# A change to a kernel

A Trainium2 kernel in raw Bass. Each change is traced through the code before it is run; then its result is given, and at the end why.

## The inputs

From the reference program:

~~~python
kernel_name = 'mk_dlrm_tower_d1_rec_r8_1ddd2b'
~~~

The reference program's inputs, by name, type and shape:

~~~text
dense_ctx: float32 [512, 16]
ids: int32 [512, 39]
tbl_0: float32 [1000, 16]
tbl_1: float32 [1250, 16]
tbl_2: float32 [1250, 16]
tbl_3: float32 [12500, 16]
tbl_4: float32 [125000, 16]
tbl_5: float32 [12500, 16]
tbl_6: float32 [1250, 16]
tbl_7: float32 [125000, 16]
tbl_8: float32 [1250, 16]
tbl_9: float32 [12500, 16]
tbl_10: float32 [1000, 16]
tbl_11: float32 [12500, 16]
tbl_12: float32 [1250, 16]
tbl_13: float32 [12500, 16]
tbl_14: float32 [1250, 16]
tbl_15: float32 [12500, 16]
tbl_16: float32 [125000, 16]
tbl_17: float32 [12500, 16]
tbl_18: float32 [125000, 16]
tbl_19: float32 [12500, 16]
tbl_20: float32 [125000, 16]
tbl_21: float32 [1000, 16]
tbl_22: float32 [12500, 16]
tbl_23: float32 [12500, 16]
tbl_24: float32 [1250, 16]
tbl_25: float32 [1000, 16]
tbl_26: float32 [125000, 16]
tbl_27: float32 [1250, 16]
tbl_28: float32 [125000, 16]
tbl_29: float32 [12500, 16]
tbl_30: float32 [1000, 16]
tbl_31: float32 [1250, 16]
tbl_32: float32 [1000, 16]
tbl_33: float32 [1250, 16]
tbl_34: float32 [125000, 16]
tbl_35: float32 [1000, 16]
tbl_36: float32 [1000, 16]
tbl_37: float32 [1250, 16]
tbl_38: float32 [1250, 16]
W_top1: float32 [400, 512]
b_top1: float32 [512]
W_top2: float32 [512, 256]
b_top2: float32 [256]
W_top3: float32 [256, 1]
L0_rec_f0: float32 [1521, 128]
L0_rec_f1: float32 [4992, 128]
L0_rec_f2: float32 [4992, 128]
~~~

## The kernel

This version passes the check below.

~~~python
import concourse.bass as bass
from concourse import mybir
from contextlib import ExitStack
F0, D, MAPS = 39, 16, 128
B, CB, SB = 512, 32, 8
CHUNKS = B // CB
COLS = CB * D
SUBS = CB // SB
BT, PER_BT = 128, 128 // CB
PAIR, PAIRS = 2 * CB, B // (2 * CB)
PARTS = 3
FH, XH = (F0 + 1) // 2, 64
SHIFTS = (F0 + 1) // 2
T0 = (SHIFTS + 2) // 3
T0_ROWS = [min(3, SHIFTS - 3 * t) * F0 for t in range(T0)]
FG = (F0 + 3) // 4
FG_ROWS = [32 * min(4, F0 - 4 * i) for i in range(FG)]
GG = MAPS // 32
HALVES = 2 * FG
RING = 4
H1, H2 = 512, 256
POOL_LO = [(0, 1, 3, 4, 6, 7, 9, 10, 12, 13, 15, 16, 18, 19), (1, 3, 5, 8, 10, 12, 14, 16, 18),
           (0, 1, 3, 4, 6, 7, 9, 10, 12, 13, 15, 16, 18, 19), (1, 3, 5, 8, 10, 12, 14, 16, 18)]
GATHER_STEPS = 24
AHEAD_Z, AHEAD_POOL, AHEAD_DVE = 3, 2, 1
PAIR_AT = (0, 1, 3, 4, 5, 7, 8)
X1_AT = (1, 3, 4, 5, 7, 8, 9)
TURN_AT, TURNED_AT, S_AT, S_COPY_AT = ([base + 2 * s for s in range(SUBS)] for base in (1, 2, 3, 4))
OUT2_AT, H1_AT, H2_AT, Y_AT = (11, 12, 13), 15, 17, 19
SPLIT_AT = (5, 6, 7, 8)
X0_TURN_AT = (10, 12)
SEL_A = 0
SEL_B = SEL_A + 3 * F0
SEL_F = SEL_B + T0 * 3 * F0
SEL_3 = SEL_F + FG * 128
IDB = SEL_3 + F0 + 1
SEL_COLS = IDB + 128
def dlrm_tower(nc, dense_t, ids, first_rows, tables, w0a, w0b, w1, w2, wt1, wt1d, wt2, wt3, bt1, bt2, sel, eye_mask, y):
    fp32, bf16, f32r, i32 = mybir.dt.float32, mybir.dt.bfloat16, mybir.dt.float32r, mybir.dt.int32
    ALU, ACT, AX = mybir.AluOpType, mybir.ActivationFunctionType, mybir.AxisListType
    with ExitStack() as ctx:
        def sb(name, shape, dt=fp32):
            return ctx.enter_context(nc.sbuf_tensor(name, shape, dt))
        def bank(name):
            return ctx.enter_context(nc.psum_tensor(name, [128, 512], fp32))
        def sem(name):
            return ctx.enter_context(nc.semaphore(name))
        sel_sb = sb("sel_sb", [128, SEL_COLS], bf16)
        sel_a = sel_sb[:, SEL_A:SEL_A + 3 * F0]
        eye_sb = sb("eye_sb", [128, 128 + SB])
        eye = eye_sb[:, 0:128]
        mask = eye_sb[:, 128:128 + SB]
        w0_sb = sb("w0_sb", [3 * F0, T0, MAPS])
        w1_hi = sb("w1_hi", [128, FG * GG, MAPS], f32r)
        w1_lo = sb("w1_lo", [128, FG * GG, MAPS], f32r)
        w2_sb = sb("w2_sb", [128, F0, MAPS])
        wt1_sb = sb("wt1_sb", [128, 3, H1])
        wt1d_sb = sb("wt1d_sb", [D, H1])
        wt2_sb = sb("wt2_sb", [128, H1 // 128, H2])
        wt3_sb = sb("wt3_sb", [128, H2 // 128])
        bt1_sb = sb("bt1_sb", [128, H1 // 128])
        bt2_sb = sb("bt2_sb", [128, H2 // 128])
        dense_sb = sb("dense_sb", [D, B])
        ids_sb = sb("ids_sb", [128, PAIRS, FH], i32)
        first_rows_sb = sb("first_rows_sb", [128, 1, FH], i32)
        ids_now = sb("ids_now", [128, 1, FH], i32)
        e_sb = sb("e_sb", [128, FH, D])
        e_rest = sb("e_rest", [128, D, FH])
        e_parts = sb("e_parts", [128, D, XH], bf16)
        x0t = sb("x0t", [128, 4, COLS], bf16)
        a_sb = sb("a_sb", [3 * F0, COLS])
        z0_sb = sb("z0_sb", [3 * F0, COLS])
        x1_sb = sb("x1_sb", [128, 2, COLS])
        x1_rep = sb("x1_rep", [128, 2, GG, COLS])
        z_sb = sb("z_sb", [128, RING, 2, COLS])
        z_hi = sb("z_hi", [128, RING, 2, COLS], f32r)
        z_lo = sb("z_lo", [128, RING, 2, COLS], f32r)
        x2_sb = sb("x2_sb", [128, COLS])
        x2t_sb = sb("x2t_sb", [128, 2, 128 + F0 + 1])
        diag_sb = sb("diag_sb", [128, 2, SB, F0 + 1])
        s_sb = sb("s_sb", [128, FG * GG, BT])
        out0 = sb("out0", [128, BT])
        out2 = sb("out2", [128, BT])
        h1_sb = sb("h1_sb", [128, H1 // 128, BT])
        h2_sb = sb("h2_sb", [128, H2 // 128, BT])
        y_sb = sb("y_sb", [1, B])
        w0_raw = z_sb[0:3 * F0, :, :, :].rearrange("p r j c -> p (r j c)")
        w0a_raw = w0_raw[:, 0:T0 * MAPS].rearrange("p (t m) -> p t m", t=T0)
        w0b_raw = w0_raw[:, T0 * MAPS:2 * T0 * MAPS].rearrange("p (t m) -> p t m", t=T0)
        rep_ps = [bank("rep_ps0"), bank("rep_ps1")]
        pair_ps = bank("pair_ps")
        x1_ps = bank("x1_ps")
        x2_ps = [bank("x2_ps0"), bank("x2_ps1")]
        turn_ps = bank("turn_ps")
        s_ps = bank("s_ps")
        first_banks = [pair_ps, s_ps, x2_ps[0], x2_ps[1]]
        consts_in = sem("consts_in")
        ids_in = sem("ids_in")
        w0_in = sem("w0_in")
        w1_in = sem("w1_in")
        late_in = sem("late_in")
        ids_moved = sem("ids_moved")
        e_in = sem("e_in")
        e_step = sem("e_step")
        e_split = sem("e_split")
        turned = sem("turned")
        x0t_ready = sem("x0t_ready")
        w0_ready = sem("w0_ready")
        w1_hi_ready = sem("w1_hi_ready")
        w1_lo_ready = sem("w1_lo_ready")
        pads_ready = sem("pads_ready")
        a_done = sem("a_done")
        a_ready = sem("a_ready")
        pair_done = sem("pair_done")
        z0_ready = sem("z0_ready")
        x1_done = sem("x1_done")
        x1_ready = sem("x1_ready")
        x1_spread = [[sem(f"x1_spread{p}{jp}") for jp in range(2)] for p in range(2)]
        rep_done = sem("rep_done")
        z_ready = sem("z_ready")
        z_hi_ready = sem("z_hi_ready")
        z_lo_pool = sem("z_lo_pool")
        z_lo_dve = sem("z_lo_dve")
        l1_done = sem("l1_done")
        x2_ready = sem("x2_ready")
        sum0_done = sem("sum0_done")
        x2t_done = sem("x2t_done")
        x2t_ready = sem("x2t_ready")
        diag_ready = sem("diag_ready")
        s_done = sem("s_done")
        s_ready = sem("s_ready")
        out2_done = sem("out2_done")
        out2_ready = sem("out2_ready")
        h1_done = sem("h1_done")
        h1_ready = sem("h1_ready")
        h2_done = sem("h2_done")
        h2_ready = sem("h2_ready")
        y_done = sem("y_done")
        y_ready = sem("y_ready")
        y_stored = sem("y_stored")
        def on_pool(n):
            return n % HALVES in POOL_LO[n // HALVES % PER_BT]
        per_tile = {pool_has: sum(on_pool(n) == pool_has for n in range(HALVES * PER_BT)) for pool_has in (True, False)}
        def wait_z_lo(eng, t, n):
            mine = on_pool(n)
            whole = n // (HALVES * PER_BT)
            count = per_tile[mine] * whole + sum(on_pool(i) == mine for i in range(n - whole * HALVES * PER_BT + 1))
            eng.wait_ge(z_lo_pool if mine else z_lo_dve, per_tile[mine] * t + count)
        LATE = 8
        SPREADS = 16 * 2 * 4
        def exists(t, k):
            return not isinstance(t, int) or 0 <= 4 * t + k < CHUNKS
        def slots(eng, one, first=None):
            one(0, -2)
            if first:
                first()
            one(0, -1)
            one(0, 0)
            with eng.Fori(0, B // BT - 1) as t:
                for k in range(1, PER_BT + 1):
                    one(t, k)
            for k in range(1, PER_BT + 1):
                one(B // BT - 1, k)
        block = ctx.enter_context(nc.Block())
        @block.sync
        def _(sp):
            sp.dma_start(sel_sb[:, :], sel.bitcast(bf16)).then_inc(consts_in, 16)
            sp.dma_start(eye_sb[:, :], eye_mask).then_inc(consts_in, 16)
            sp.dma_start(w0a_raw, w0a).then_inc(w0_in, 16)
            sp.dma_start(w0b_raw, w0b).then_inc(w0_in, 16)
            sp.dma_start(s_sb[:, :, :], w1).then_inc(w1_in, 16)
            sp.dma_start(w2_sb[:, :, :], w2).then_inc(late_in, 16)
            sp.dma_start(wt1_sb[:, :, :], wt1).then_inc(late_in, 16)
            sp.dma_start(wt1d_sb[:, :], wt1d).then_inc(late_in, 16)
            sp.dma_start(wt2_sb[:, :, :], wt2).then_inc(late_in, 16)
            sp.dma_start(wt3_sb[:, :], wt3).then_inc(late_in, 16)
            sp.dma_start(bt1_sb[:, :], bt1).then_inc(late_in, 16)
            sp.dma_start(bt2_sb[:, :], bt2).then_inc(late_in, 16)
            sp.dma_start(dense_sb[:, :], dense_t).then_inc(late_in, 16)
            def slot(t, k):
                n = k + 1
                if exists(t, n):
                    sp.wait_ge(x1_ready, 4 * t + n + 1)
                    for j in range(GG):
                        for r in range(4):
                            sp.dma_start(x1_rep[32 * r:32 * r + 32, n % 2, j, :],
                                         x1_sb[32 * j:32 * j + 32, n % 2, :]).then_inc(x1_spread[n % 2][j // 2], 16)
            slots(sp, slot)
            sp.wait_ge(y_ready, B // BT)
            sp.dma_start(y, y_sb[:, :]).then_inc(y_stored, 16)
            sp.wait_ge(y_stored, 16)
        @block.gpsimd
        def _(pool):
            pool.dma_start(ids_sb[:, :, :], ids).then_inc(ids_in, 16)
            pool.dma_start(first_rows_sb[:, :, :], first_rows).then_inc(ids_in, 16)
            nc.gpsimd.memset(e_sb[:, FH - 1, :], 0.0).then_inc(pads_ready, 1)
            nc.gpsimd.memset(e_parts[:, :, PARTS * FH:], 0.0).then_inc(pads_ready, 1)
            for half in range(2):
                nc.gpsimd.memset(x2t_sb[:, half, 128 + F0:], 1.0).then_inc(pads_ready, 1)
            pool.wait_ge(ids_in, 32)
            def gather(pair, step):
                if step == 0:
                    if not isinstance(pair, int) or pair > 0:
                        pool.wait_ge(e_split, pair)
                    nc.gpsimd.tensor_tensor(ids_now[:, :, :], ids_sb[:, bass.ds(pair, 1), :],
                                            first_rows_sb[:, :, :], ALU.add).then_inc(ids_moved, 1)
                    return
                for i in range(FH * (step - 1) // (GATHER_STEPS - 1), FH * step // (GATHER_STEPS - 1)):
                    rows = 128 if FH + i < F0 else XH
                    pool.indirect_dma_start(
                        out=e_sb[0:rows, i, :], out_offset=None, in_=tables,
                        in_offset=bass.IndirectOffsetOnAxis(ap=ids_now[0:rows, 0, i:i + 1], axis=0)).then_inc(e_in, 16)
            gather(0, 0)
            pool.wait_ge(pads_ready, 4)
            pool.wait_ge(ids_moved, 1)
            for step in range(1, GATHER_STEPS):
                gather(0, step)
            def slot(t, k):
                for h in range(HALVES):
                    if k % 2 == 1 and h == 1 and exists(t, k + 3):
                        pool.wait_ge(ids_moved, 2 * t + (k + 3) // 2 + 1)
                    if h in S_AT and exists(t, k - 1):
                        s = S_AT.index(h)
                        pool.wait_ge(x2t_ready, SUBS * 4 * t + SUBS * (k - 1) + s + 1)
                        nc.gpsimd.tensor_tensor(
                            diag_sb[:, s % 2, :, :],
                            x2t_sb[:, s % 2, 128:].rearrange("p (a f) -> p a f", a=1).broadcast_to([128, SB, F0 + 1]),
                            mask.rearrange("p (b a) -> p b a", a=1).broadcast_to([128, SB, F0 + 1]),
                            ALU.mult).then_inc(diag_ready, 1)
                    n = HALVES * k + h + AHEAD_POOL
                    if exists(t, k + (h + AHEAD_POOL) // HALVES) and on_pool(n):
                        pool.wait_ge(z_hi_ready, HALVES * 4 * t + n + 1)
                        if not isinstance(t, int) or HALVES * 4 * t + n >= RING:
                            pool.wait_ge(l1_done, HALVES * 4 * t + n + 1 - RING)
                        nc.gpsimd.tensor_tensor(z_lo[:, n % RING, :, :], z_sb[:, n % RING, :, :],
                                                z_hi[:, n % RING, :, :].bitcast(fp32),
                                                ALU.subtract).then_inc(z_lo_pool, 1)
                    if k % 2 == 1 and exists(t, k + 3):
                        gather(2 * t + (k + 3) // 2, h)
                    if k % 2 == 0 and k > -2 and h < GATHER_STEPS - HALVES and exists(t, k + 2):
                        gather(2 * t + (k + 2) // 2, HALVES + h)
            slots(pool, slot)
        @block.scalar
        def _(act):
            act.wait_ge(w1_in, 16)
            nc.scalar.activation(w1_hi[:, :, :], s_sb[:, :, :], ACT.Copy).then_inc(w1_hi_ready, 1)
            def slot(t, k):
                for h in range(HALVES):
                    if h == 0 and exists(t, k - 1):
                        act.wait_ge(l1_done, HALVES * 4 * t + HALVES * k)
                        nc.scalar.activation(x2_sb[:, :], x2_ps[(k - 1) % 2][:, :], ACT.Copy).then_inc(x2_ready, 1)
                    if h in TURNED_AT and exists(t, k - 1):
                        s = TURNED_AT.index(h)
                        act.wait_ge(x2t_done, SUBS * 4 * t + SUBS * (k - 1) + s + 1)
                        nc.scalar.activation(x2t_sb[:, s % 2, 0:128 + F0], turn_ps[:, 0:128 + F0], ACT.Copy)\
                            .then_inc(x2t_ready, 1)
                    if h in S_COPY_AT and exists(t, k - 1):
                        s = S_COPY_AT.index(h)
                        act.wait_ge(s_done, SUBS * 4 * t + SUBS * (k - 1) + s + 1)
                        at = (k - 1) % PER_BT * CB + s * SB
                        nc.scalar.activation(s_sb[:, 0:F0 + 1, at:at + SB].rearrange("p f b -> p b f"),
                                             s_ps[:, 0:SB * (F0 + 1)].rearrange("p (b f) -> p b f", b=SB),
                                             ACT.Copy).then_inc(s_ready, 1)
                    if h == X1_AT[-1] and exists(t, k + 1):
                        act.wait_ge(x1_done, 4 * t + k + 2)
                        if not isinstance(t, int) or 4 * t + k + 1 >= 2:
                            for jp in range(2):
                                act.wait_ge(x1_spread[(k + 1) % 2][jp], SPREADS * (2 * t) + SPREADS * ((k + 1) // 2))
                            act.wait_ge(sum0_done, 4 * t + k)
                        nc.scalar.activation(x1_sb[:, (k + 1) % 2, :], x1_ps[:, :], ACT.Copy).then_inc(x1_ready, 1)
                    if k % 2 == 0 and h - 1 in X0_TURN_AT and exists(t, k + 2):
                        part = X0_TURN_AT.index(h - 1)
                        act.wait_ge(turned, 4 * t + k + 2 + part + 1)
                        for q in range(2):
                            last = nc.scalar.activation(
                                x0t[:, (k + 2 + q) % 4, :].rearrange("p (s d b) -> p d s b", s=SUBS, d=D)
                                [:, D // 2 * part:D // 2 * (part + 1), :, :],
                                turn_ps[:, :].rearrange("p (d q s b) -> p d q s b", d=D // 2, q=2, s=SUBS)
                                [:, :, q, :, :], ACT.Copy)
                        last.then_inc(x0t_ready, 1)
                    if h == 19 and exists(t, k + 2):
                        act.wait_ge(a_done, 4 * t + k + 3)
                        nc.scalar.activation(a_sb[:, :], pair_ps[0:3 * F0, :], ACT.Copy).then_inc(a_ready, 1)
                    if k == PER_BT and h == OUT2_AT[-1] + 1:
                        act.wait_ge(out2_done, t + 1)
                        nc.scalar.activation(out2[:, :], s_ps[:, 0:BT], ACT.Copy).then_inc(out2_ready, 1)
                    if k == PER_BT and h == H1_AT + 1:
                        act.wait_ge(late_in, 16 * LATE)
                        act.wait_ge(h1_done, t + 1)
                        for m in range(H1 // 128):
                            last = nc.scalar.activation(h1_sb[:, m, :], turn_ps[:, m * BT:(m + 1) * BT], ACT.Relu,
                                                        bias=bt1_sb[:, m:m + 1])
                        last.then_inc(h1_ready, 1)
                    if k == PER_BT and h == H2_AT + 1:
                        act.wait_ge(h2_done, t + 1)
                        for m in range(H2 // 128):
                            last = nc.scalar.activation(h2_sb[:, m, :], s_ps[:, m * BT:(m + 1) * BT], ACT.Relu,
                                                        bias=bt2_sb[:, m:m + 1])
                        last.then_inc(h2_ready, 1)
                    n = HALVES * k + h + AHEAD_Z
                    if exists(t, k + (h + AHEAD_Z) // HALVES):
                        act.wait_ge(z_ready, HALVES * 4 * t + n + 1)
                        if not isinstance(t, int) or HALVES * 4 * t + n >= RING:
                            act.wait_ge(l1_done, HALVES * 4 * t + n + 1 - RING)
                        nc.scalar.activation(z_hi[:, n % RING, :, :], z_sb[:, n % RING, :, :],
                                             ACT.Copy).then_inc(z_hi_ready, 1)
                if k == PER_BT:
                    act.wait_ge(y_done, t + 1)
                    row = t * BT if isinstance(t, int) else act.snap(t * BT)
                    nc.scalar.activation(y_sb[:, bass.ds(row, BT)], turn_ps[0:1, 0:BT], ACT.Copy).then_inc(y_ready, 1)
            slots(act, slot)
        @block.vector
        def _(dve):
            dve.wait_ge(w0_in, 32)
            nc.vector.tensor_tensor(w0_sb[:, :, :], w0a_raw, w0b_raw, ALU.add).then_inc(w0_ready, 1)
            dve.wait_ge(w1_hi_ready, 1)
            nc.vector.tensor_tensor(w1_lo[:, :, :], s_sb[:, :, :], w1_hi[:, :, :].bitcast(fp32),
                                    ALU.subtract).then_inc(w1_lo_ready, 1)
            e_df = e_sb[:, :, :].rearrange("p f d -> p d f")
            def split(pair, step):
                def part(i):
                    return e_parts[:, :, FH * i:FH * (i + 1)]
                if step == 0:
                    dve.wait_ge(e_in, 16 * FH * pair + 16 * FH)
                    if not isinstance(pair, int) or pair > 0:
                        dve.wait_ge(turned, 2 * pair)
                    nc.vector.tensor_copy(part(0), e_df).then_inc(e_step, 1)
                    dve.wait_ge(e_step, 3 * pair + 1)
                if step == 1:
                    nc.vector.tensor_tensor(e_rest[:, :, :], e_df, part(0), ALU.subtract).then_inc(e_step, 1)
                    dve.wait_ge(e_step, 3 * pair + 2)
                if step == 2:
                    nc.vector.tensor_copy(part(1), e_rest[:, :, :]).then_inc(e_step, 1)
                    dve.wait_ge(e_step, 3 * pair + 3)
                if step == 3:
                    nc.vector.tensor_tensor(part(2), e_rest[:, :, :], part(1), ALU.subtract).then_inc(e_split, 1)
            dve.wait_ge(pads_ready, 4)
            for step in range(4):
                split(0, step)
            def slot(t, k):
                for h in range(HALVES):
                    if exists(t, k + (h + AHEAD_Z) // HALVES):
                        n = HALVES * k + h + AHEAD_Z
                        i, jp = n % HALVES // 2, n % 2
                        dve.wait_ge(rep_done, FG * 4 * t + n // 2 + 1)
                        if n % HALVES < 2:
                            at = k + 1
                            dve.wait_ge(x1_spread[at % 2][jp], SPREADS * (2 * t) + SPREADS * (at // 2 + 1))
                        if not isinstance(t, int) or HALVES * 4 * t + n >= RING:
                            dve.wait_ge(z_hi_ready, HALVES * 4 * t + n + 1 - RING)
                            wait_z_lo(dve, t, n - RING)
                        nc.vector.tensor_tensor(
                            z_sb[:, n % RING, :, :],
                            rep_ps[n // 2 % 2][:, :].rearrange("p (a c) -> p a c", a=1).broadcast_to([128, 2, COLS]),
                            x1_rep[:, n // HALVES % 2, 2 * jp:2 * jp + 2, :],
                            ALU.mult).then_inc(z_ready, 1)
                    if h in PAIR_AT and k != -1 and exists(t, k + 1):
                        i = PAIR_AT.index(h)
                        rows = T0_ROWS[i]
                        dve.wait_ge(pair_done, T0 * 4 * t + T0 * (k + 1) + i + 1)
                        nc.vector.tensor_tensor(z0_sb[0:rows, :], pair_ps[0:rows, :], a_sb[0:rows, :],
                                                ALU.mult).then_inc(z0_ready, 1)
                    n = HALVES * k + h + AHEAD_DVE
                    if exists(t, k + (h + AHEAD_DVE) // HALVES) and not on_pool(n):
                        dve.wait_ge(z_hi_ready, HALVES * 4 * t + n + 1)
                        if not isinstance(t, int) or HALVES * 4 * t + n >= RING:
                            dve.wait_ge(l1_done, HALVES * 4 * t + n + 1 - RING)
                        nc.vector.tensor_tensor(z_lo[:, n % RING, :, :], z_sb[:, n % RING, :, :],
                                                z_hi[:, n % RING, :, :].bitcast(fp32),
                                                ALU.subtract).then_inc(z_lo_dve, 1)
                    if h == 3 and exists(t, k - 1):
                        at = (k - 1) % PER_BT * CB
                        dve.wait_ge(x1_ready, 4 * t + k)
                        nc.vector.tensor_reduce(
                            out0[:, at:at + CB].rearrange("p (s b) -> p s b", s=SUBS),
                            x1_sb[:, (k - 1) % 2, :].rearrange("p (s d b) -> p s b d", s=SUBS, d=D),
                            axis=AX.X, op=ALU.add).then_inc(sum0_done, 1)
                    if k % 2 == 0 and k > -2 and h in SPLIT_AT and exists(t, k + 2):
                        split(2 * t + (k + 2) // 2, SPLIT_AT.index(h))
            def first_pairs():
                dve.wait_ge(w0_ready, 1)
                dve.wait_ge(a_ready, 1)
                for i, rows in enumerate(T0_ROWS):
                    dve.wait_ge(pair_done, i + 1)
                    nc.vector.tensor_tensor(z_sb[0:rows, i // 2, i % 2, :], first_banks[i % 4][0:rows, :],
                                            a_sb[0:rows, :], ALU.mult).then_inc(z0_ready, 1)
            slots(dve, slot, first_pairs)
        @block.tensor
        def _(pe):
            pe.wait_ge(consts_in, 32)
            def slot(t, k):
                for h in range(HALVES):
                    i = h // 2
                    turns_x0 = k % 2 == 0 and h in X0_TURN_AT and exists(t, k + 2)
                    if turns_x0 and h == X0_TURN_AT[0]:
                        pe.wait_ge(e_split, 2 * t + (k + 2) // 2 + 1)
                        if exists(t, k - 1):
                            pe.wait_ge(x2t_ready, SUBS * 4 * t + SUBS * k)
                    if turns_x0 and h == X0_TURN_AT[1]:
                        pe.wait_ge(x0t_ready, 4 * t + k + 3)
                    if h % 2 == 0 and exists(t, k + (i + 2) // FG):
                        g = FG * k + i + 2
                        at = (k + (i + 2) // FG) % 4
                        f = (i + 2) % FG
                        if g % FG == 0:
                            pe.wait_ge(x0t_ready, 4 * t + 2 * ((k + 1) // 2 + 1))
                        if not isinstance(t, int) or FG * 4 * t + g >= 2:
                            pe.wait_ge(z_ready, HALVES * 4 * t + 2 * (g - 1))
                        nc.tensor.matmul(rep_ps[g % 2][:, :], sel_sb[:, SEL_F + 128 * f:SEL_F + 128 * (f + 1)],
                                         x0t[:, at, :], start=True, stop=True).then_inc(rep_done, 1)
                    if h in X1_AT and k != -1 and exists(t, k + 1):
                        q = X1_AT.index(h)
                        rows = T0_ROWS[q]
                        pe.wait_ge(z0_ready, T0 * 4 * t + T0 * (k + 1) + q + 1)
                        if q == 0:
                            pe.wait_ge(x1_ready, 4 * t + k + 1)
                        mm = nc.tensor.matmul(x1_ps[:, :], w0_sb[0:rows, q, :], z0_sb[0:rows, :],
                                              start=(q == 0), stop=(q == T0 - 1))
                        if q == T0 - 1:
                            mm.then_inc(x1_done, 1)
                    if h in PAIR_AT and k != -1 and exists(t, k + 1):
                        q = PAIR_AT.index(h)
                        rows = T0_ROWS[q]
                        if q == 0:
                            pe.wait_ge(a_ready, 4 * t + k + 2)
                        nc.tensor.matmul(pair_ps[0:rows, :],
                                         sel_sb[:, SEL_B + 3 * F0 * q:SEL_B + 3 * F0 * q + rows],
                                         x0t[:, (k + 1) % 4, :], start=True, stop=True).then_inc(pair_done, 1)
                    if h in TURN_AT and exists(t, k - 1):
                        s = TURN_AT.index(h)
                        if s == 0:
                            pe.wait_ge(x2_ready, 4 * t + k)
                            pairs = 2 * t + (k + 1) // 2 + 1
                            pe.wait_ge(x0t_ready, 2 * (pairs if not isinstance(t, int) else min(pairs, PAIRS)))
                        else:
                            pe.wait_ge(x2t_ready, SUBS * 4 * t + SUBS * (k - 1) + s)
                        nc.tensor.transpose(turn_ps[:, 0:128], x2_sb[:, 128 * s:128 * s + 128], eye)
                        nc.tensor.matmul(turn_ps[:, 128:128 + F0], x0t[:, (k - 1) % 4, 128 * s:128 * s + 128],
                                         sel_sb[:, SEL_3:SEL_3 + F0], start=True, stop=True).then_inc(x2t_done, 1)
                    if turns_x0:
                        part = X0_TURN_AT.index(h)
                        for d in range(D // 2):
                            for half in range(2):
                                rows = slice(XH * half, XH * (half + 1))
                                mm = nc.tensor.matmul(turn_ps[rows, PAIR * d:PAIR * (d + 1)],
                                                      e_parts[rows, D // 2 * part + d, :],
                                                      sel_sb[rows, IDB + XH * half:IDB + XH * half + PAIR],
                                                      start=True, stop=True)
                        mm.then_inc(turned, 1)
                    if h == 19 and exists(t, k + 2):
                        pe.wait_ge(x0t_ready, 4 * t + 2 * ((k + 2) // 2 + 1))
                        nc.tensor.matmul(pair_ps[0:3 * F0, :], sel_a, x0t[:, (k + 2) % 4, :],
                                         start=True, stop=True).then_inc(a_done, 1)
                    if k == PER_BT and h in OUT2_AT:
                        q = OUT2_AT.index(h)
                        if q == 0:
                            pe.wait_ge(late_in, 16 * LATE)
                            pe.wait_ge(s_ready, SUBS * 4 * t + SUBS * PER_BT)
                        for f in range(F0 * q // len(OUT2_AT), F0 * (q + 1) // len(OUT2_AT)):
                            mm = nc.tensor.matmul(s_ps[:, 0:BT], w2_sb[:, f, :], s_sb[:, f, :],
                                                  start=(f == 0), stop=(f == F0 - 1))
                        if f == F0 - 1:
                            mm.then_inc(out2_done, 1)
                    if k == PER_BT and h == H1_AT:
                        pe.wait_ge(out2_ready, t + 1)
                        pe.wait_ge(sum0_done, 4 * t + 4)
                        if exists(t, k + 2):
                            pe.wait_ge(x0t_ready, 4 * t + k + 4)
                        for m in range(H1 // 128):
                            cols = slice(m * 128, (m + 1) * 128)
                            to = turn_ps[:, m * BT:(m + 1) * BT]
                            nc.tensor.matmul(to, wt1_sb[:, 0, cols], out0[:, :], start=True, stop=False)
                            nc.tensor.matmul(to, wt1_sb[:, 1, cols], s_sb[:, F0, :], start=False, stop=False)
                            nc.tensor.matmul(to, wt1_sb[:, 2, cols], out2[:, :], start=False, stop=False)
                            mm = nc.tensor.matmul(to, wt1d_sb[:, cols], dense_sb[:, bass.ds(t * BT, BT)],
                                                  start=False, stop=True)
                        mm.then_inc(h1_done, 1)
                    if k == PER_BT and h == H2_AT:
                        pe.wait_ge(h1_ready, t + 1)
                        for m in range(H2 // 128):
                            for q in range(H1 // 128):
                                mm = nc.tensor.matmul(s_ps[:, m * BT:(m + 1) * BT], wt2_sb[:, q, m * 128:(m + 1) * 128],
                                                      h1_sb[:, q, :], start=(q == 0), stop=(q == H1 // 128 - 1))
                        mm.then_inc(h2_done, 1)
                    if k == PER_BT and h == Y_AT:
                        pe.wait_ge(h2_ready, t + 1)
                        for q in range(H2 // 128):
                            mm = nc.tensor.matmul(turn_ps[0:1, 0:BT], wt3_sb[:, q:q + 1], h2_sb[:, q, :],
                                                  start=(q == 0), stop=(q == H2 // 128 - 1))
                        mm.then_inc(y_done, 1)
                    if exists(t, k):
                        n = HALVES * k + h
                        if n == 0 and isinstance(t, int) and t == 0:
                            pe.wait_ge(w1_lo_ready, 1)
                        wait_z_lo(pe, t, n)
                        rows = FG_ROWS[i]
                        for jj in range(2):
                            w = GG * i + 2 * (h % 2) + jj
                            acc = x2_ps[k % 2][:, :]
                            hi, lo = z_hi[0:rows, n % RING, jj, :], z_lo[0:rows, n % RING, jj, :]
                            nc.tensor.matmul(acc, w1_hi[0:rows, w, :], hi, start=(w == 0), stop=False)
                            nc.tensor.matmul(acc, w1_hi[0:rows, w, :], lo, start=False, stop=False)
                            mm = nc.tensor.matmul(acc, w1_lo[0:rows, w, :], hi, start=False,
                                                  stop=(w == FG * GG - 1))
                        mm.then_inc(l1_done, 1)
                    if h in S_AT and exists(t, k - 1):
                        s = S_AT.index(h)
                        pe.wait_ge(diag_ready, SUBS * 4 * t + SUBS * (k - 1) + s + 1)
                        if s > 0:
                            pe.wait_ge(s_ready, SUBS * 4 * t + SUBS * (k - 1) + s)
                        nc.tensor.matmul(s_ps[:, 0:SB * (F0 + 1)], x2t_sb[:, s % 2, 0:128],
                                         diag_sb[:, s % 2, :, :].rearrange("p b f -> p (b f)"),
                                         start=True, stop=True).then_inc(s_done, 1)
            def first_pairs():
                def select(i):
                    if i >= 4:
                        pe.wait_ge(z0_ready, i - 3)
                    nc.tensor.matmul(first_banks[i % 4][0:T0_ROWS[i], :],
                                     sel_sb[:, SEL_B + 3 * F0 * i:SEL_B + 3 * F0 * i + T0_ROWS[i]],
                                     x0t[:, 0, :], start=True, stop=True).then_inc(pair_done, 1)
                pe.wait_ge(a_ready, 1)
                for i in range(4):
                    select(i)
                pe.wait_ge(w0_ready, 1)
                for i, rows in enumerate(T0_ROWS):
                    pe.wait_ge(z0_ready, i + 1)
                    mm = nc.tensor.matmul(x1_ps[:, :], w0_sb[0:rows, i, :], z_sb[0:rows, i // 2, i % 2, :],
                                          start=(i == 0), stop=(i == T0 - 1))
                    if i + 4 < T0:
                        select(i + 4)
                mm.then_inc(x1_done, 1)
            slots(pe, slot, first_pairs)
def constants():
    import numpy as np
    one = 0x3F80
    sel = np.zeros((128, SEL_COLS), np.uint16)
    f = np.arange(F0)
    for part in range(PARTS):
        row = f // FH * XH + part * FH + f % FH
        for s in range(3):
            sel[row, SEL_A + s * F0 + f] = one
        for s in range(SHIFTS):
            sel[row[(f + s) % F0], SEL_B + s * F0 + f] = one
        for field in range(F0):
            sel[row[field], SEL_F + 32 * field:SEL_F + 32 * (field + 1)] = one
        sel[row, SEL_3 + f] = one
    sel[np.arange(128), IDB + np.arange(128)] = one
    eye_mask = np.zeros((128, 128 + SB), np.float32)
    eye_mask[np.arange(128), np.arange(128)] = 1
    eye_mask[np.arange(128), 128 + np.arange(128) % SB] = 1
    return sel, eye_mask
def kernel(dense_ctx, ids, W_top1, b_top1, W_top2, b_top2, W_top3, L0_rec_f0, L0_rec_f1, L0_rec_f2, **tables):
    import numpy as np
    import concourse.bacc as bacc
    from concourse.bass_utils import run_bass_kernel_spmd
    sel, eye_mask = constants()
    f = np.arange(F0)
    def pair_rows(w, mirrored):
        out = np.zeros((3 * F0, T0, MAPS), np.float32)
        for s in range(1 if mirrored else 0, SHIFTS):
            g = (f + s) % F0
            out[s % 3 * F0 + f, s // 3] = w[g * F0 + f if mirrored else f * F0 + g]
        return out
    f0, f1, f2 = (np.asarray(a) for a in (L0_rec_f0, L0_rec_f1, L0_rec_f2))
    padded = np.zeros((4 * FG, MAPS, MAPS), np.float32)
    padded[0:F0] = f1.reshape(F0, MAPS, MAPS)
    def by_half(a):
        a = np.concatenate([a, np.zeros((len(a), 2 * FH - F0), np.int32)], axis=1)
        return a.reshape(-1, PAIR, 2, FH).transpose(2, 1, 0, 3).reshape(2 * PAIR, -1, FH)
    table_rows = [len(tables[f"tbl_{i}"]) for i in range(F0)]
    first_rows = np.array([sum(table_rows[:i]) for i in range(F0)], np.int32)
    arrays = {
        "dense_t": np.asarray(dense_ctx).T,
        "ids_in": by_half(np.asarray(ids)),
        "first_rows": by_half(np.tile(first_rows, (PAIR, 1))),
        "tables": np.concatenate([np.asarray(tables[f"tbl_{i}"]) for i in range(F0)]),
        "w0a": pair_rows(f0, False),
        "w0b": pair_rows(f0, True),
        "w1": padded.reshape(FG, 4, GG, 32, MAPS).transpose(1, 3, 0, 2, 4).reshape(128, FG * GG, MAPS),
        "w2": f2.reshape(F0, MAPS, MAPS).transpose(1, 0, 2),
        "wt1": np.asarray(W_top1)[0:3 * MAPS].reshape(3, MAPS, H1).transpose(1, 0, 2),
        "wt1d": np.asarray(W_top1)[3 * MAPS:],
        "wt2": np.asarray(W_top2).reshape(H1 // 128, 128, H2).transpose(1, 0, 2),
        "wt3": np.asarray(W_top3).reshape(H2 // 128, 128).T,
        "bt1": np.asarray(b_top1).reshape(H1 // 128, 128).T,
        "bt2": np.asarray(b_top2).reshape(H2 // 128, 128).T,
        "sel": sel,
        "eye_mask": eye_mask,
    }
    arrays = {"in_" + n: np.ascontiguousarray(a) for n, a in arrays.items()}
    nc = bacc.Bacc("TRN2", target_bir_lowering=False, num_devices=1)
    a = {n: nc.dram_tensor(n, x.shape, mybir.dt.from_np(x.dtype), kind="ExternalInput").ap() for n, x in arrays.items()}
    y = nc.dram_tensor("out_y", (1, B), mybir.dt.float32, kind="ExternalOutput").ap()
    dlrm_tower(nc, a["in_dense_t"], a["in_ids_in"], a["in_first_rows"], a["in_tables"], a["in_w0a"], a["in_w0b"],
               a["in_w1"], a["in_w2"], a["in_wt1"], a["in_wt1d"], a["in_wt2"], a["in_wt3"], a["in_bt1"], a["in_bt2"],
               a["in_sel"], a["in_eye_mask"], y)
    r = run_bass_kernel_spmd(nc, [arrays], core_ids=[0])
    return r.results[0]["out_y"].reshape(B, 1)
~~~

## The check

Each version is built for the chip and then run in the instruction-level simulator with its race detector on. The run must end, and the outputs must be finite and agree with the reference within bounds. A version can fail by a data race, a semaphore race, a deadlock, NaN or inf, wrong values, a read of memory that it has not written, or a refusal by the build. The simulator fills memory that was never written with NaN and refuses most reads of bytes that still belong to an earlier tile.

## Change 1, to the kernel above

~~~diff
--- before.py
+++ after.py
@@ -25,8 +25,8 @@
 AHEAD_Z, AHEAD_POOL, AHEAD_DVE = 3, 2, 1
 PAIR_AT = (0, 1, 3, 4, 5, 7, 8)
 X1_AT = (1, 3, 4, 5, 7, 8, 9)
-TURN_AT, TURNED_AT, S_AT, S_COPY_AT = ([base + 2 * s for s in range(SUBS)] for base in (1, 2, 3, 4))
-OUT2_AT, H1_AT, H2_AT, Y_AT = (11, 12, 13), 15, 17, 19
+OUT2_AT, H1_AT, H2_AT, Y_AT = range(11, 21), 22, 24, 33
+SUM0_AT = 6
 SPLIT_AT = (5, 6, 7, 8)
 X0_TURN_AT = (10, 12)
 SEL_A = 0
@@ -35,6 +35,9 @@
 SEL_3 = SEL_F + FG * 128
 IDB = SEL_3 + F0 + 1
 SEL_COLS = IDB + 128
+def s_at(k):
+    start = 5 if k == 1 else 1
+    return [[start + i + 2 * s for s in range(SUBS)] for i in range(4)]
 def dlrm_tower(nc, dense_t, ids, first_rows, tables, w0a, w0b, w1, w2, wt1, wt1d, wt2, wt3, bt1, bt2, sel, eye_mask, y):
     fp32, bf16, f32r, i32 = mybir.dt.float32, mybir.dt.bfloat16, mybir.dt.float32r, mybir.dt.int32
     ALU, ACT, AX = mybir.AluOpType, mybir.ActivationFunctionType, mybir.AxisListType
@@ -154,13 +157,20 @@
             one(0, -2)
             if first:
                 first()
-            one(0, -1)
-            one(0, 0)
-            with eng.Fori(0, B // BT - 1) as t:
+            for k in range(-1, PER_BT + 1):
+                one(0, k)
+            with eng.Fori(1, B // BT - 1) as t:
                 for k in range(1, PER_BT + 1):
                     one(t, k)
             for k in range(1, PER_BT + 1):
                 one(B // BT - 1, k)
+            one(B // BT, 1)
+        def mlp_step(t, k, h):
+            if k == PER_BT:
+                return t, h
+            if k == 1 and (not isinstance(t, int) or t > 0):
+                return t - 1, HALVES + h
+            return None, None
         block = ctx.enter_context(nc.Block())
         @block.sync
         def _(sp):
@@ -216,11 +226,13 @@
             for step in range(1, GATHER_STEPS):
                 gather(0, step)
             def slot(t, k):
+                turn_at, turned_at, diag_at, copy_at = s_at(k)
                 for h in range(HALVES):
+                    tile, step = mlp_step(t, k, h)
                     if k % 2 == 1 and h == 1 and exists(t, k + 3):
                         pool.wait_ge(ids_moved, 2 * t + (k + 3) // 2 + 1)
-                    if h in S_AT and exists(t, k - 1):
-                        s = S_AT.index(h)
+                    if h in diag_at and exists(t, k - 1):
+                        s = diag_at.index(h)
                         pool.wait_ge(x2t_ready, SUBS * 4 * t + SUBS * (k - 1) + s + 1)
                         nc.gpsimd.tensor_tensor(
                             diag_sb[:, s % 2, :, :],
@@ -245,17 +257,19 @@
             act.wait_ge(w1_in, 16)
             nc.scalar.activation(w1_hi[:, :, :], s_sb[:, :, :], ACT.Copy).then_inc(w1_hi_ready, 1)
             def slot(t, k):
+                turn_at, turned_at, diag_at, copy_at = s_at(k)
                 for h in range(HALVES):
+                    tile, step = mlp_step(t, k, h)
                     if h == 0 and exists(t, k - 1):
                         act.wait_ge(l1_done, HALVES * 4 * t + HALVES * k)
                         nc.scalar.activation(x2_sb[:, :], x2_ps[(k - 1) % 2][:, :], ACT.Copy).then_inc(x2_ready, 1)
-                    if h in TURNED_AT and exists(t, k - 1):
-                        s = TURNED_AT.index(h)
+                    if h in turned_at and exists(t, k - 1):
+                        s = turned_at.index(h)
                         act.wait_ge(x2t_done, SUBS * 4 * t + SUBS * (k - 1) + s + 1)
                         nc.scalar.activation(x2t_sb[:, s % 2, 0:128 + F0], turn_ps[:, 0:128 + F0], ACT.Copy)\
                             .then_inc(x2t_ready, 1)
-                    if h in S_COPY_AT and exists(t, k - 1):
-                        s = S_COPY_AT.index(h)
+                    if h in copy_at and exists(t, k - 1):
+                        s = copy_at.index(h)
                         act.wait_ge(s_done, SUBS * 4 * t + SUBS * (k - 1) + s + 1)
                         at = (k - 1) % PER_BT * CB + s * SB
                         nc.scalar.activation(s_sb[:, 0:F0 + 1, at:at + SB].rearrange("p f b -> p b f"),
@@ -281,22 +295,27 @@
                     if h == 19 and exists(t, k + 2):
                         act.wait_ge(a_done, 4 * t + k + 3)
                         nc.scalar.activation(a_sb[:, :], pair_ps[0:3 * F0, :], ACT.Copy).then_inc(a_ready, 1)
-                    if k == PER_BT and h == OUT2_AT[-1] + 1:
-                        act.wait_ge(out2_done, t + 1)
+                    if step == OUT2_AT[-1] + 1:
+                        act.wait_ge(out2_done, tile + 1)
                         nc.scalar.activation(out2[:, :], s_ps[:, 0:BT], ACT.Copy).then_inc(out2_ready, 1)
-                    if k == PER_BT and h == H1_AT + 1:
+                    if step == H1_AT + 1:
                         act.wait_ge(late_in, 16 * LATE)
-                        act.wait_ge(h1_done, t + 1)
+                        act.wait_ge(h1_done, tile + 1)
                         for m in range(H1 // 128):
                             last = nc.scalar.activation(h1_sb[:, m, :], turn_ps[:, m * BT:(m + 1) * BT], ACT.Relu,
                                                         bias=bt1_sb[:, m:m + 1])
                         last.then_inc(h1_ready, 1)
-                    if k == PER_BT and h == H2_AT + 1:
-                        act.wait_ge(h2_done, t + 1)
+                    if step == H2_AT + 1:
+                        act.wait_ge(h2_done, tile + 1)
                         for m in range(H2 // 128):
                             last = nc.scalar.activation(h2_sb[:, m, :], s_ps[:, m * BT:(m + 1) * BT], ACT.Relu,
                                                         bias=bt2_sb[:, m:m + 1])
                         last.then_inc(h2_ready, 1)
+                    if step == Y_AT + 1:
+                        act.wait_ge(y_done, tile + 1)
+                        row = tile * BT if isinstance(t, int) else act.snap(tile * BT)
+                        nc.scalar.activation(y_sb[:, bass.ds(row, BT)], turn_ps[0:1, 0:BT],
+                                             ACT.Copy).then_inc(y_ready, 1)
                     n = HALVES * k + h + AHEAD_Z
                     if exists(t, k + (h + AHEAD_Z) // HALVES):
                         act.wait_ge(z_ready, HALVES * 4 * t + n + 1)
@@ -304,10 +323,6 @@
                             act.wait_ge(l1_done, HALVES * 4 * t + n + 1 - RING)
                         nc.scalar.activation(z_hi[:, n % RING, :, :], z_sb[:, n % RING, :, :],
                                              ACT.Copy).then_inc(z_hi_ready, 1)
-                if k == PER_BT:
-                    act.wait_ge(y_done, t + 1)
-                    row = t * BT if isinstance(t, int) else act.snap(t * BT)
-                    nc.scalar.activation(y_sb[:, bass.ds(row, BT)], turn_ps[0:1, 0:BT], ACT.Copy).then_inc(y_ready, 1)
             slots(act, slot)
         @block.vector
         def _(dve):
@@ -338,7 +353,9 @@
             for step in range(4):
                 split(0, step)
             def slot(t, k):
+                turn_at, turned_at, diag_at, copy_at = s_at(k)
                 for h in range(HALVES):
+                    tile, step = mlp_step(t, k, h)
                     if exists(t, k + (h + AHEAD_Z) // HALVES):
                         n = HALVES * k + h + AHEAD_Z
                         i, jp = n % HALVES // 2, n % 2
@@ -368,7 +385,9 @@
                         nc.vector.tensor_tensor(z_lo[:, n % RING, :, :], z_sb[:, n % RING, :, :],
                                                 z_hi[:, n % RING, :, :].bitcast(fp32),
                                                 ALU.subtract).then_inc(z_lo_dve, 1)
-                    if h == 3 and exists(t, k - 1):
+                    if h == SUM0_AT and exists(t, k - 1):
+                        if tile is not None and k == 1:
+                            dve.wait_ge(h1_done, tile + 1)
                         at = (k - 1) % PER_BT * CB
                         dve.wait_ge(x1_ready, 4 * t + k)
                         nc.vector.tensor_reduce(
@@ -388,8 +407,13 @@
         @block.tensor
         def _(pe):
             pe.wait_ge(consts_in, 32)
+            def wait_x0_turned(t, k):
+                pairs = 2 * t + (k + 1) // 2 + 1
+                pe.wait_ge(x0t_ready, 2 * (pairs if not isinstance(t, int) else min(pairs, PAIRS)))
             def slot(t, k):
+                turn_at, turned_at, diag_at, copy_at = s_at(k)
                 for h in range(HALVES):
+                    tile, step = mlp_step(t, k, h)
                     i = h // 2
                     turns_x0 = k % 2 == 0 and h in X0_TURN_AT and exists(t, k + 2)
                     if turns_x0 and h == X0_TURN_AT[0]:
@@ -426,12 +450,13 @@
                         nc.tensor.matmul(pair_ps[0:rows, :],
                                          sel_sb[:, SEL_B + 3 * F0 * q:SEL_B + 3 * F0 * q + rows],
                                          x0t[:, (k + 1) % 4, :], start=True, stop=True).then_inc(pair_done, 1)
-                    if h in TURN_AT and exists(t, k - 1):
-                        s = TURN_AT.index(h)
+                    if h in turn_at and exists(t, k - 1):
+                        s = turn_at.index(h)
                         if s == 0:
                             pe.wait_ge(x2_ready, 4 * t + k)
-                            pairs = 2 * t + (k + 1) // 2 + 1
-                            pe.wait_ge(x0t_ready, 2 * (pairs if not isinstance(t, int) else min(pairs, PAIRS)))
+                            wait_x0_turned(t, k)
+                            if tile is not None and k == 1:
+                                pe.wait_ge(h1_ready, tile + 1)
                         else:
                             pe.wait_ge(x2t_ready, SUBS * 4 * t + SUBS * (k - 1) + s)
                         nc.tensor.transpose(turn_ps[:, 0:128], x2_sb[:, 128 * s:128 * s + 128], eye)
@@ -451,8 +476,8 @@
                         pe.wait_ge(x0t_ready, 4 * t + 2 * ((k + 2) // 2 + 1))
                         nc.tensor.matmul(pair_ps[0:3 * F0, :], sel_a, x0t[:, (k + 2) % 4, :],
                                          start=True, stop=True).then_inc(a_done, 1)
-                    if k == PER_BT and h in OUT2_AT:
-                        q = OUT2_AT.index(h)
+                    if step is not None and step in OUT2_AT:
+                        q = OUT2_AT.index(step)
                         if q == 0:
                             pe.wait_ge(late_in, 16 * LATE)
                             pe.wait_ge(s_ready, SUBS * 4 * t + SUBS * PER_BT)
@@ -461,29 +486,30 @@
                                                   start=(f == 0), stop=(f == F0 - 1))
                         if f == F0 - 1:
                             mm.then_inc(out2_done, 1)
-                    if k == PER_BT and h == H1_AT:
-                        pe.wait_ge(out2_ready, t + 1)
-                        pe.wait_ge(sum0_done, 4 * t + 4)
-                        if exists(t, k + 2):
-                            pe.wait_ge(x0t_ready, 4 * t + k + 4)
+                    if step == H1_AT:
+                        pe.wait_ge(out2_ready, tile + 1)
+                        pe.wait_ge(sum0_done, 4 * tile + 4)
+                        wait_x0_turned(t, k)
                         for m in range(H1 // 128):
                             cols = slice(m * 128, (m + 1) * 128)
                             to = turn_ps[:, m * BT:(m + 1) * BT]
                             nc.tensor.matmul(to, wt1_sb[:, 0, cols], out0[:, :], start=True, stop=False)
                             nc.tensor.matmul(to, wt1_sb[:, 1, cols], s_sb[:, F0, :], start=False, stop=False)
                             nc.tensor.matmul(to, wt1_sb[:, 2, cols], out2[:, :], start=False, stop=False)
-                            mm = nc.tensor.matmul(to, wt1d_sb[:, cols], dense_sb[:, bass.ds(t * BT, BT)],
+                            mm = nc.tensor.matmul(to, wt1d_sb[:, cols], dense_sb[:, bass.ds(tile * BT, BT)],
                                                   start=False, stop=True)
                         mm.then_inc(h1_done, 1)
-                    if k == PER_BT and h == H2_AT:
-                        pe.wait_ge(h1_ready, t + 1)
+                    if step == H2_AT:
+                        pe.wait_ge(h1_ready, tile + 1)
                         for m in range(H2 // 128):
                             for q in range(H1 // 128):
                                 mm = nc.tensor.matmul(s_ps[:, m * BT:(m + 1) * BT], wt2_sb[:, q, m * 128:(m + 1) * 128],
                                                       h1_sb[:, q, :], start=(q == 0), stop=(q == H1 // 128 - 1))
                         mm.then_inc(h2_done, 1)
-                    if k == PER_BT and h == Y_AT:
-                        pe.wait_ge(h2_ready, t + 1)
+                    if step == Y_AT:
+                        pe.wait_ge(h2_ready, tile + 1)
+                        if exists(t, k - 1):
+                            pe.wait_ge(x2t_ready, SUBS * 4 * t + SUBS * k)
                         for q in range(H2 // 128):
                             mm = nc.tensor.matmul(turn_ps[0:1, 0:BT], wt3_sb[:, q:q + 1], h2_sb[:, q, :],
                                                   start=(q == 0), stop=(q == H2 // 128 - 1))
@@ -503,8 +529,10 @@
                             mm = nc.tensor.matmul(acc, w1_lo[0:rows, w, :], hi, start=False,
                                                   stop=(w == FG * GG - 1))
                         mm.then_inc(l1_done, 1)
-                    if h in S_AT and exists(t, k - 1):
-                        s = S_AT.index(h)
+                    if h in diag_at and exists(t, k - 1):
+                        s = diag_at.index(h)
+                        if s == 0 and tile is not None and k == 1:
+                            pe.wait_ge(h2_ready, tile + 1)
                         pe.wait_ge(diag_ready, SUBS * 4 * t + SUBS * (k - 1) + s + 1)
                         if s > 0:
                             pe.wait_ge(s_ready, SUBS * 4 * t + SUBS * (k - 1) + s)
~~~

### Trace

1. Diff, hunk by hunk.
- Constants: `OUT2_AT` becomes steps 11..20, `H1_AT` 22, `H2_AT` 24, `Y_AT` 33. `SUM0_AT = 6` is new, and the four `*_AT` lists go.
- `s_at(k)`: turn/turned/diag/copy start at 5,6,7,8 for k=1 and at 1,2,3,4 otherwise.
- `slots`: tile 0 is fully static, `Fori(1, 3)` follows, then tile 3, then an extra `one(4, 1)`. `mlp_step` maps (t,4,h) to (t,h) and (t,1,h) to (t-1,20+h).
- gpsimd: `diag_at` only.
- scalar: `turned_at`, `copy_at`; out2, h1_sb and h2_sb move to steps 21, 23, 25; the y copy moves to step 34.
- vector: sum into `out0` moves from h=3 to h=6, with a wait on `h1_done` at k=1.
- tensor: `wait_x0_turned` helper; new waits on `h1_ready` (turn), `x2t_ready` (Y), `h2_ready` (diag); the MLP reads `tile`.

2. Loop coverage. BT tiles are 4, CHUNKS 16, SUBS 4, HALVES 20. Slots run t=0 with k=-2..4, t=1,2 in the loop with k=1..4, t=3 with k=1..4, then (4,1). Each tile's MLP begins in (t,4) and ends in (t+1,1). Tile 0 ends in (1,1), the first dynamic trip; tile 3 ends in (4,1). In (0,1) `mlp_step` returns None, so `step == 22` is false and `step is not None and` guards the `in`. In (4,1), `exists(4, 0)` tests 16 < 16 and is false, as is every larger k, so only MLP steps issue. In the dynamic trips the farthest chunk is 4*2+6=14, which exists. `t - 1` is plain arithmetic on the loop value, and subtraction from such expressions already occurs in `n + 1 - RING`.

3. out2 accumulation over ten steps. The bounds 39*q//10 are 0,3,7,11,15,19,23,27,31,35,39, so no part is empty. `start` fires at f=0 and `stop` at f=38. Does anything else write `s_ps` between step 11 and step 20? In (t,4) diag ends at h=9. In (t,1) diag begins at h=7 and H2 at h=4. Nothing intervenes, so no other `first_mm` clears that bank's bits. Before q=0, `s_ready >= 16t+16` is exactly chunk 3, s=3, so ACT has finished reading the bank. This wait uses t, and q==0 only occurs at k=4, where t is the tile.

4. `s_ps` handover. ACT copies out2 at h=1 of (t,1) after `out2_done`; PE at h=2 waits `out2_ready` and is in order, so H2 at h=4 follows the copy. ACT reads H2 at h=5. PE's diag s=0 at h=7 waits `h2_ready, tile+1`. Closed on both sides.

5. `turn_ps` handover. Its users are x0 turns at (t-1,4) h=10,12, H1 at (t,1) h=2, x2 turns at h=5,7,9,11, Y at h=13, and then (t,2) h=1.
- H1: `wait_x0_turned(t,1)` gives pairs 2t+2, so `x0t_ready >= 4t+4`; at t=1 that is 8, the pair loaded in (0,4). At t=3 it is 16; at t=4, min(10,8) gives 16, the total. The earlier x2t copies were ordered by `s_ready` in step 3.
- First turn at h=5: `h1_ready, tile+1` covers ACT's Relu reads.
- Y: `x2t_ready >= 16t+4` is chunk 0, s=3, the last copy of that bank. In (4,1) that wait is skipped, but no turns were issued there, and PE took `h1_ready` at H2.
- (t,2) turn: it waits `x2_ready, 4t+2`. ACT issues that x2 copy at h=0 of k=2, after the y copy at h=14 of k=1; the Trainium skill states ACT's queue is strict FIFO, so the count implies the y read is past.

6. SBUF overwrite: `out0`. H1 now reads tile t-1's `out0` in slot (t,1), where DVE also writes chunk 0 of tile t. Is that ordered? `dve.wait_ge(h1_done, tile + 1)` precedes the reduce at h=6; `h1_done` sits on the last H1 matmul, and matmuls complete in program order. H1 itself waits `sum0_done >= 4*tile+4`, all four chunks. At t=0 tile is None, and no earlier reader exists.

7. SBUF overwrite: `s_sb`. H1 and out2 read it; ACT rewrites columns from (t,1) h=8. ACT at h=3 has already waited `h1_done, tile+1`, and the out2 matmuls precede H1 on PE. Ordered. `h1_sb`, `out2` and `h2_sb` are rewritten a tile later, after ACT's waits on `h2_done`, `h1_done` and `y_done`.

8. `x1_sb` with the later sum. ACT rewrites the slot at h=9, after `sum0_done, 4t+k`; the sum at h=6 of slot k supplies count 4t+k. Does ACT at h=9 block anything DVE needs by h=6? DVE h=6 wants `h1_done` from PE h=2, which wants ACT h=1. No cycle.

9. Late turns at k=1. `x2_sb` is read until h=11 and rewritten at k=2 h=0, after ACT saw `x2t_done` for s=3 at h=12. `x0t` slot 0 is rewritten at k=2 h=11, after the `x2t_ready` wait at h=10. `x2_ps[0]` is restarted in slot 2, after PE passed `x2_ready` at h=5 of slot 1. `diag_sb` and `x2t_sb` keep their relative offsets, since all four lists shift by 4; copy s=3 ends at h=14, before k=2's first.

10. Deadlock check of the new waits, slot (1,1).
- PE h=2 needs ACT h=1. ACT's h=0 z_hi, n=23, needs `l1_done` 20 relative, PE's previous slot, and z from DVE h=0, whose rep g=11 was issued at the previous h=18.
- PE h=4 needs ACT h=3. ACT's h=2 z_hi, n=25, needs l1 count 22 (PE h=1) and rep g=12 (PE h=0).
- PE h=7 needs ACT h=5; ACT's h=4, n=27, needs l1 count 24, PE h=3.
- PE h=13 Y needs ACT h=12, which needs PE's turn at h=11 and z_hi n=34 at h=11, l1 count 11 within the slot, PE h=10.
- ACT h=14 needs Y at PE h=13, issued before that half's own l1.
Every edge points to an earlier position.

11. Removed waits. The old H1 guard `x0t_ready, 4t+k+4` is replaced by the helper with the right value (step 5). The block at the end of ACT's slot moves whole, with `y_done, tile+1`; its column is (t-1)*128, or 384 at t=4. `dense_sb` uses the same tile offset. SP still waits `y_ready` 4, and four increments are made.

12. Weighing. No uncovered access or cycle was found. The riskiest new access is the write of `out0` chunk 0 beside the delayed H1, closed by `dve.wait_ge(h1_done, tile + 1)`; next is the shared `turn_ps` bank, closed by `h1_ready` and `x2t_ready`. The forecast is that the version passes.

Verdict before the run: it passes the check (chance of passing: 88 in 100).

### Result

The version passed the check.

## Why change 1 passed

A near version deadlocked:

~~~text
DeadlockException: Deadlock detected!
simulate(): machine quiescent with 39 timeline(s) still parked — deadlock:
  core 0 I-151: parked on SemWait { wait: SyncWait { sync_type: semaphore, id: 120, ant_name: Some("x1_ready"), wait_mode: sem_ge_imm, wait_value: Some(6), wait_reg: None }, receive_overhead_ns: 0 }
  core 0 I-1768: parked on SemWait { wait: SyncWait { sync_type: semaphore, id: 126, ant_name: Some("z_ready"), wait_mode: sem_ge_imm, wait_value: Some(91), wait_reg: None }, receive_overhead_ns: 4 }
[cut]
~~~

From that version to this one:

~~~diff
--- before.py
+++ after.py
@@ -387,5 +387,5 @@
                                                 ALU.subtract).then_inc(z_lo_dve, 1)
                     if h == SUM0_AT and exists(t, k - 1):
-                        if tile is not None:
+                        if tile is not None and k == 1:
                             dve.wait_ge(h1_done, tile + 1)
                         at = (k - 1) % PER_BT * CB
@@ -509,4 +509,6 @@
                     if step == Y_AT:
                         pe.wait_ge(h2_ready, tile + 1)
+                        if exists(t, k - 1):
+                            pe.wait_ge(x2t_ready, SUBS * 4 * t + SUBS * k)
                         for q in range(H2 // 128):
                             mm = nc.tensor.matmul(turn_ps[0:1, 0:BT], wt3_sb[:, q:q + 1], h2_sb[:, q, :],
~~~

The riskiest point is the handover of `out0`. H1 of a tile now runs at h=2 of the next tile's k=1 slot, so the vector engine must hold back the reduce that overwrites `out0` there, and only there. `mlp_step` also returns a tile at k=4, namely t itself, whose H1 comes later. The passing line is `if tile is not None and k == 1:`.

The near version lacked `k == 1`. It also lacked the `x2t_ready` wait before Y, but in this kernel, whose semaphores are only incremented and waited on with `wait_ge`, adding a wait cannot remove a deadlock. In slot (0,4) the vector engine would then wait at h=6 for `h1_done` 1 before the reduce of chunk 3. H1 of tile 0 waits for `sum0_done` 4, which that very reduce supplies: a cycle that follows from the code.

The message fits. By h=6 the vector engine has issued z for n = 80+6+3 = 89, so `z_ready` reaches 90. The scalar engine at h=7 needs 91, the printed value. `x1_ready` 6 is the copy of chunk 5, due from the scalar engine at h=9 of that slot, which it never reaches. The `h1_done` wait itself is not among the printed lines, so its place is likely by these counts.

At k=1 the wait names tile t-1, whose H1 needs only earlier reduces.

The trace in hindsight. The forecast was right. Step 6 decided it, with steps 8 and 10: `h1_done` orders the `out0` overwrite without a cycle at k=1. The account has a gap: step 6 omits the guard `k == 1`, which step 1 names without saying why it is needed, and steps 8 and 10 follow the added waits only in the k=1 slot, so the k=4 slot, where the near version's cycle lies, was not tested. The pass settles that no cycle or reported race arises in the simulator at these shapes; timing on the chip was not run.

To carry over. When a step is moved into the next tile's slot and a helper names its tile in more than one slot, check each slot where a wait on that step fires, and whether the waiting instruction feeds the step.
